# A change to a kernel

A Trainium2 kernel in raw Bass. Each change is traced through the code before it is run; then its result is given, and at the end why.

## The inputs

From the reference program:

~~~python
kernel_name = 'mk_adaln_attn_ffn_d2_seqx_r8_e5ee10'
~~~

The reference program's inputs, by name, type and shape:

~~~text
x: float32 [4, 256, 256]
fside_BxSxS_0: float32 [4, 256, 256]
cond_512: float32 [4, 64]
L0_cond_w: float32 [256]
L0_cond_u: float32 [256]
L0_attn_Wq: float32 [3072, 256]
L0_attn_Wk: float32 [3072, 256]
L0_attn_Wv: float32 [2048, 256]
L0_attn_Wo: float32 [256, 2048]
L0_cond2_w: float32 [256]
L0_cond2_u: float32 [256]
L0_ffn_w1: float32 [1024, 256]
L0_ffn_b1: float32 [1024]
L0_ffn_gamma: float32 [1024]
L0_ffn_beta: float32 [1024]
L0_ffn_w2: float32 [256, 1024]
L0_ffn_b2: float32 [256]
L1_cond_w: float32 [256]
L1_cond_u: float32 [256]
L1_attn_q_a_w: float32 [192, 256]
L1_attn_q_a_ln_w: float32 [192]
L1_attn_q_b_w: float32 [3072, 192]
L1_attn_kv_a_w: float32 [128, 256]
L1_attn_kv_a_ln_w: float32 [64]
L1_attn_kv_b_w: float32 [4096, 64]
L1_attn_o_w: float32 [256, 2048]
L1_attn_idx_wq_b_w: float32 [2048, 192]
L1_attn_idx_wk_w: float32 [128, 256]
L1_attn_idx_kn_w: float32 [128]
L1_attn_idx_kn_b: float32 [128]
L1_attn_idx_wproj_w: float32 [16, 256]
L1_cond2_w: float32 [256]
L1_cond2_u: float32 [256]
L1_ffn_W_up: float32 [1024, 256]
L1_ffn_W_gate: float32 [1024, 256]
L1_ffn_W_down: float32 [256, 1024]
~~~

## The kernel

This version passes the check below. Parts that the changes do not touch are left out, as marked.

~~~python
from contextlib import ExitStack
import numpy as np
import concourse.bass as bass
from concourse import mybir
F32 = mybir.dt.float32
F32R = mybir.dt.float32r
BF16 = mybir.dt.bfloat16
ACT = mybir.ActivationFunctionType
ALU = mybir.AluOpType
AX = mybir.AxisListType
P = 128
B, T, C = 4, 256, 256
N = B * T
# ... lines 14 to 17 left out
DN, DR = 128, 64
# ... lines 19 to 22 left out
HALF = N // 2
MAGIC = 12582912.0
SWAP = [p ^ 16 for p in range(32)]
class Chain:
    def __init__(self, eng, sem):
        self.eng, self.sem, self.n, self.reg, self.k = eng, sem, 0, None, 0
# ... lines 29 to 37 left out
    def loop(self, reg, start, k):
        self.at, self.reg, self.k, self.start = self.n, reg, k, start
        self.n -= start * k
    def close(self, rounds):
        took = self.n + self.start * self.k - self.at
        assert took == self.k, f"the body takes {took} steps"
        self.n, self.reg = self.at + rounds * self.k, None
def pick(t, at, cols):
    if isinstance(at, int):
        return t[:, at, cols]
    return t[:, bass.ds(at, 1), cols].rearrange("p a n -> p (a n)")
def adaln_block(nc, a, out, stop=None, dbgo=None):
    ctx = ExitStack()
    def sem(name):
        return ctx.enter_context(nc.semaphore(name))
    total = nc.sbuf_usable_end
    base0 = (nc.sbuf_base + 63) // 64 * 64
    class Arena:
        def __init__(self, at):
            self.at = at
# ... lines 58 to 64 stand in the diff
        keep = Arena(base0)
        gtok = keep("gtok", [P, 3 * KC, NT, P])
        xtok = keep("xtok", [P, NT, C])
        yhi = keep("yhi", [P, KC, N], F32R)
# ... lines 69 to 78 stand in the diff
        ew = keep("ew", [P, 4 * KC])
        w1q = keep("w1q", [P, KC, F], BF16)
        w2q = keep("w2q", [P, NF, C], BF16)
        wsum = keep("wsum", [P, 8])
        wmean = keep("wmean", [P, 8])
        wrec = keep("wrec", [P, 8])
        half = keep("half", [P, 4])
        clipc = keep("clipc", [P, 2])
        m = Arena(keep.at)
        tabc = m("tabc", [P, HALF])
        tabs = m("tabs", [P, HALF])
        kt = m("kt", [P, KC, N])
        ek = m("ek", [P, KC, N])
        ekv = m("ekv", [P, KC, N])
        gbuf = [m(n, [P, HALF]) for n in ("nf", "nb", "df", "db", "euk", "dd")]
        nb, db = gbuf[1], gbuf[3]
        gg = m("gg", [P, HALF])
        wst, whi, wlo = ([m(f"{n}{x}", [P, KC, 384], F32 if n == "wst" else F32R) for x in range(2)]
                         for n in ("wst", "whi", "wlo"))
        wvst = m("wvst", [P, KC, 256])
        wvhi = m("wvhi", [P, KC, 256], F32R)
# ... lines 100 to 111 stand in the diff
        rsh = [m(f"rsh{x}", [P, HALF]) for x in range(2)]
        negm = [m(f"negm{x}", [P, 2]) for x in range(2)]
        sums = [m(f"sums{x}", [P, 2]) for x in range(2)]
        rsum = [m(f"rsum{x}", [P, 2]) for x in range(2)]
        pre = Arena(at)
        xt = pre("xt", [P, KC, N])
        y32 = pre("y32", [P, KC, N])
        gbuf2 = [pre(n + "2", [P, HALF]) for n in ("nf", "nb", "df", "db", "euk", "dd")]
        assert pre.at <= at_end
        def gate_buffers(gu, prologue=False):
            return gbuf2 if prologue and gu % 2 else gbuf
        R0 = keep.at
        e = Arena(R0 + 4096)
        wtern = [e(f"wtern{x}", [P, 2048]) for x in range(2)]
# ... lines 126 to 131 stand in the diff
        ikt = k2("ikt", [P, N])
        vl = k2("vl", [P, NT, KVR])
        iw = k2("iw", [P, NT, H])
        wabs = k2("wabs", [P, 2, H * KVR])
        wvo = k2("wvo", [P, PAIRS, C])
        at2 = k2.at
        hw = Arena(at2)("hw", [P, H, 576])
        q2 = Arena(at2)
        qrhi = q2("qrhi", [P, 2, N], F32R)
        qrlo = q2("qrlo", [P, 2, N], F32R)
        e = Arena(hw_end := at2 + H * 576 * 4)
# ... lines 143 to 151 left out
        e = Arena(hw_end)
        wfst = Arena(R0)("wfst", [P, KC, 464])
        f_ = Arena(R0 + 4096)
        wfhi = f_("wfhi", [P, KC, 464], F32R)
        wflo = f_("wflo", [P, KC, 464], F32R)
        ropec, ropes = (f_(n, [P, 2, DR]) for n in ("ropec", "ropes"))
# ... lines 158 to 168 left out
        rp = f_("rp", [P, 4, DR])
        fs = [f_(f"fs{x}", [P, 32]) for x in range(2)]
        assert f_.at <= R0 + 32 * 1024, f_.at - R0
        i1 = Arena(R0 + 32 * 1024)
        tabc1, tabs1 = (i1(n, [P, HALF]) for n in ("tabc1", "tabs1"))
# ... lines 174 to 176 left out
        assert i1.at <= R0 + 42 * 1024, i1.at - R0
        i1 = Arena(R0)
        tabc2, tabs2 = (i1(n, [P, HALF]) for n in ("tabc2", "tabs2"))
        it1 = [i1(f"it{x}", [P, HALF]) for x in range(2)]
        ish = [i1(f"ish{x}", [P, HALF]) for x in range(2)]
        acc = i1("acc", [P, NT, T])
        ust = i1("ust", [P, 2048])
        assert i1.at <= R0 + 32 * 1024, i1.at - R0
        i2 = Arena(q2.at)
        iq = [i2(f"iq{x}", [P, N]) for x in range(2)]
        rl = [i2(f"rl{x}", [P, 384]) for x in range(4)]
        top8 = i2("top8", [P, NT, 8])
        biasb = i2("biasb", [P, NT, T], BF16)
        causb = i2("causb", [P, 2, T], BF16)
        p1 = [i2(f"p1{x}", [P, 384]) for x in range(2)]
        pt1 = [i2(f"pt1{x}", [P, 384]) for x in range(2)]
        ot1 = i2("ot1", [P, N])
        negm1 = [i2(f"negm1{x}", [P, 2]) for x in range(2)]
        sums1 = [i2(f"sums1{x}", [P, 2]) for x in range(2)]
# ... lines 196 to 201 stand in the diff
        silu = [j1(f"silu{x}", [P, HALF]) for x in range(2)]
        h32 = [j1(f"h32{x}", [P, HALF]) for x in range(2)]
        xo = [j1(f"xo{x}", [P, 2 * C]) for x in range(2)]
# ... lines 205 to 211 stand in the diff
        out_bank = ps[7]
        up_bank, gate_bank, down_bank = ps[0:2], ps[2:4], ps[4:6]
        qturn = [ps[x][:, 0:C // 2].bitcast(BF16) for x in range(2)]
        turn2 = ps[2][:, :].bitcast(BF16)
        ffn1 = [[ps[3], ps[4]], [ps[5], ps[6]]]
        ffn2 = [ps[7], ps[7]]
        fturn, fproj, fout = ps[0:2], ps[2:4], ps[4:6]
# ... lines 219 to 225 left out
        s_euk, s_scan, s_dd, s_sums, s_gg, s_gused = (sem(n) for n in (
# ... lines 227 to 230 left out
        s_chunk, s_free = sem("chunk_ready"), [sem(f"chunk_bank{x}_free") for x in range(2)]
        s_qk, s_rope, s_v = sem("qk_ready"), sem("rope_ready"), sem("v_ready")
        s_shuf, s_t2 = sem("rope_swapped"), sem("rope_sin_ready")
# ... lines 234 to 239 stand in the diff
        s_pause = sem("pause")
        phase = sem("phase_done")
        in_e, in_hw, in_f, in_i, in_i2 = (sem("in_" + n) for n in ("e", "hw", "f", "i", "i2"))
        in_t0 = [sem(f"in_tern{k}") for k in range(2)]
        s_abs, s_tot, s_wscale, s_round, s_tern = (sem(n) for n in (
# ... lines 245 to 262 left out
        j_abs, j_tot, j_scale, j_round, j_tern = (sem("j_" + n) for n in ("abs", "total", "scale", "rounded", "ternary"))
# ... lines 264 to 267 left out
        def barrier(eng, k):
            eng.drain().then_inc(phase, 1)
# ... lines 270 to 308 left out
        NGATED = 6
# ... lines 310 to 332 left out
        def _(sp):
            sp.dma_start(par[:, :, :], a["par"]).then_inc(in_par, 16)
            sp.dma_start(condb[:, :, :], a["cond"]).then_inc(in_par, 16)
# ... lines 336 to 354 left out
            sp.wait_ge(s_gused, 2 * NGATED + 1)
            sp.wait_ge(s_rev, 2 * NGATED + 1)
# ... lines 357 to 421 left out
                    sp.dma_start(out[:, bass.ds(n * 4 + 2 * x, 2), :], xo[x][:, :].rearrange("p (t c) -> p t c", t=2)).then_inc(j_out[x], 16)
            for x in range(2):
                sp.wait_ge(j_out[x], 16 + 16 * NT // 4)
# ... lines 425 to 431 stand in the diff
            ch.wait()
            for t in (ident, identb):
                gp.affine_select(out=t[:, :], in_=t[:, :], compare_op=ALU.not_equal, fill=1.0, base=0,
                                 pattern=[[-1, P]], channel_multiplier=1).then_inc(s_const, 1)
            def gate_sums(gu, kcols, prologue=False):
                nf, nb, df, db, euk, dd = gate_buffers(gu, prologue)
                gp.wait_ge(s_scan, gu + 1)
                ch.did(gp.tensor_tensor(nf[:, :], nf[:, :], nb[:, :], ALU.add))
                ch.did(gp.tensor_tensor(df[:, :], df[:, :], db[:, :], ALU.add))
# ... lines 441 to 443 left out
                ch.did(gp.tensor_tensor(nf[:, :], nf[:, :], nb[:, :], ALU.add))
                gp.tensor_tensor(df[:, :], df[:, :], dd[:, :], ALU.add).then_inc(s_sums, 1)
            def split_w(x, hd):
                gp.wait_ge(s_whi, hd + 1)
                gp.tensor_tensor(wlo[x][:, :, :], wst[x][:, :, :], whi[x][:, :, :].bitcast(F32), ALU.subtract).then_inc(s_wlo, 1)
            def split_wv(i):
                gp.wait_ge(s_wvhi, i + 1)
                gp.tensor_tensor(wvlo[:, :, :], wvst[:, :, :], wvhi[:, :, :].bitcast(F32), ALU.subtract).then_inc(s_wvlo, 1)
            def rope_sin(rn):
                for w in range(2):
                    gp.wait_ge(s_shuf, rn + w + 1)
                    gp.tensor_tensor(rsh[w][:, :], rsh[w][:, :], tabs[:, :], ALU.mult).then_inc(s_t2, 1)
            gp.wait_ge(in_k, 16)
            for gu in range(2 * KC):
                bh, c = divmod(gu, KC)
                gate_sums(gu, kt[:, c, bh * HALF:(bh + 1) * HALF], True)
                if gu == 0:
                    split_w(0, 0)
                    split_wv(0)
            gp.wait_ge(in_tab, 32)
# ... lines 464 to 469 stand in the diff
                if not last:
                    split_w(0, i * 2 + 2)
                    split_wv(i + 1)
                    rope_sin(i * 4 + 4)
                if g:
                    gate_sums(i * 2 + 5, pick(kt, i % 2, slice(HALF, N)))
                if not last:
                    split_w(1, i * 2 + 3)
            pairs(gp, body, ch, 8)
            barrier(gp, 1)
            if stop == 1:
                return
            ch.step(gp.memset(wabs[QR - P:P, 1, :], 0.0))
            gp.wait_ge(in_e, 64)
            def steps(t, x, on):
                if on(1):
                    gp.wait_ge(e_ve, t)
                    gp.tensor_tensor(sm[1 - x][:, 9:10], sm[1 - x][:, 8:9], half[:, 0:1], ALU.pow).then_inc(e_rstd, 1)
                if on(2):
                    gp.tensor_tensor(xb[x][:, :], pick(xtok, t - 2, slice(0, C)), b2b[:, :], ALU.add).then_inc(e_xb, 1)
                if on(1):
                    gp.wait_ge(e_z, t)
                    ch.step(gp.tensor_tensor(hb[1 - x][:, :], hb[1 - x][:, :], gamb[:, :], ALU.mult))
                    gp.tensor_tensor(hb[1 - x][:, :], hb[1 - x][:, :], betb[:, :], ALU.add).then_inc(e_beta, 1)
# ... lines 494 to 497 left out
            gp.tensor_tensor(wflo[:, :, :], wfst[:, :, :], wfhi[:, :, :].bitcast(F32), ALU.subtract).then_inc(f_wlo, 1)
            barrier(gp, 2)
            def fsteps(t, x, on):
                if on(1):
                    gp.wait_ge(f_bn, t)
                    gp.tensor_tensor(fs[1 - x][:, 12:15], fs[1 - x][:, 8:11], half[:, 0:3], ALU.pow).then_inc(f_rstd, 1)
            skewed(gp, fsteps)
            def split_q(n, x):
                gp.wait_ge(q_whi, n + 1)
                gp.tensor_tensor(wilo[x][:, :, :], wi[x][:, :, :], wihi[x][:, :, :].bitcast(F32), ALU.subtract).then_inc(q_wlo, 1)
            split_q(0, 0)
            split_q(1, 1)
            barrier(gp, 3)
            if stop == 25:
# ... lines 512 to 517 stand in the diff
                                 pattern=[[0, B], [-1, T]], channel_multiplier=1).then_inc(i_init, 1)
                gp.affine_select(out=causb[:, qt, :], in_=causb[:, qt, :], compare_op=ALU.is_ge, fill=-1e9, base=qt * P,
                                 pattern=[[-1, T]], channel_multiplier=1).then_inc(i_init, 1)
            def rope_q(n, x, w, tab, first=False):
# ... lines 522 to 525 left out
                gp.tensor_tensor(iq[x][:, w * HALF:(w + 1) * HALF], ish[w][:, :], it1[w][:, :], ALU.add).then_inc(q_ready, 1)
# ... lines 527 to 550 left out
            for k in range(3):
                gp.wait_ge(j_clip, 2 * k + 2)
                gp.tensor_scalar(wt[k][:, :], uround[:, :], -1.0, 1.0, ALU.mult, ALU.add).then_inc(j_tern, 1)
# ... lines 554 to 561 left out
            with gp.Fori(0, 2) as n:
                for f in range(NF):
                    gp.wait_ge(j_hhi, n * NF + (f + 1))
                    gp.tensor_tensor(hlo[:, f, :], h32[f % 2][:, :], hhi[:, f, :].bitcast(F32), ALU.subtract).then_inc(j_hlo, 1)
        @block.scalar
        def _(act):
# ... lines 568 to 580 left out
            def split_w(x, hd):
                act.wait_ge(in_w[x], (hd - x) * 8 + 16)
                act.wait_ge(s_wused, hd + 1)
                act.activation(whi[x][:, :, :], wst[x][:, :, :], ACT.Copy).then_inc(s_whi, 1)
            def split_wv(i):
                act.wait_ge(in_wv, i * 16 + 16)
                act.wait_ge(s_wvused, i + 1)
                act.activation(wvhi[:, :, :], wvst[:, :, :], ACT.Copy).then_inc(s_wvhi, 1)
            def copy_chunk(g, bank, dst, done, scale=1.0, src=None):
                act.wait_ge(s_chunk, g + 1)
                src = chunk_bank[bank][:, :] if src is None else src
                act.activation(dst, src, ACT.Copy, scale=scale).then_inc(done, 1)
                act.drain().then_inc(s_free[bank], 1)
            QS = DN ** -0.5
            def qkv_chunk(g, bank, x, kind, w):
                if kind == "q":
                    copy_chunk(g, bank, qn[x][:, w * HALF:(w + 1) * HALF], s_qk, QS)
                elif kind == "k":
# ... lines 599 to 604 stand in the diff
                    last = act.activation(pr[par_][:, q, :], score_bank[par_][:, q * T:(q + 1) * T], ACT.Exp,
                                          bias=negm[par_][:, q:q + 1], accum_out=sums[par_][:, q:q + 1])
                last.then_inc(s_exp, 1)
            def upper_y(gu):
                bh, c = divmod(gu, KC)
                cols = slice(bh * HALF, (bh + 1) * HALF)
                act.wait_ge(s_y, gu + 1)
                act.activation(yhi[:, c, cols], y32[:, c, cols], ACT.Copy).then_inc(s_yhi, 1)
# ... lines 613 to 629 left out
                first_chunk(n)
            upper_y(2)
            first_chunk(3)
# ... lines 633 to 641 stand in the diff
                for src, r in ((ekv, nb), (ek, db)):
                    act.activation(r[:, :], pick(src, ci, slice(bh * HALF, (bh + 1) * HALF)), ACT.Copy)
                act.drain().then_inc(s_rev, 1)
            gate_copy(4, 0, 0)
            def ternary_abs(k):
# ... lines 647 to 649 left out
                act.activation(wround[:, :], wtern[k][:, :], ACT.Abs, accum_out=wsum[:, k:k + 1]).then_inc(s_abs, 1)
            def ternary_round(k):
# ... lines 652 to 655 left out
                act.activation(wround[:, :], wtern[k][:, :], ACT.Copy, bias=MAGIC, scale=wrec[:, k:k + 1]).then_inc(s_round, 1)
            def body(i, g, last):
                for h, (front, tail) in enumerate(chunks(g, last)):
                    for s in range(4):
# ... lines 660 to 671 left out
                        for kind, w in front[s]:
                            gi, bank = chunk_at(i, h, kind, w), bank_at(i, h, kind, w)
                            if kind in "qk":
                                qkv_chunk(gi, bank, 1 - h, kind, w)
# ... lines 676 to 681 stand in the diff
                            gate_copy(i * 2 + (5 + h), i % 2 if h == 0 else (i + 1) % 2, 1 - h)
                        for kind, w in tail[s]:
                            if kind == "v":
# ... lines 685 to 689 left out
            def latent_copy(n):
                act.wait_ge(s_hw, n + 1)
                bank = ps[n % 2]
                if n < 4:
                    k, g8 = n % 2, n // 2
                    rows = P if k == 0 else QR - P
                    act.activation(wabs[0:rows, k, g8 * 512:(g8 + 1) * 512], bank[0:rows, :], ACT.Copy).then_inc(s_hwc, 1)
                else:
                    act.activation(wvo[:, 2 * (n - 4):2 * (n - 4) + 2, :].rearrange("p a b -> p (a b)"), bank[:, :], ACT.Copy).then_inc(s_hwc, 1)
            def steps(t, x, on):
                if isinstance(t, int) and t == NT:
                    act.wait_ge(in_f, 16 * 7)
                    act.activation(wfhi[:, :, :], wfst[:, :, :], ACT.Copy).then_inc(f_w, 1)
                if on(0):
                    act.wait_ge(e_scale, t + 1)
                    act.activation(y[x][:, :], y[x][:, :], ACT.Copy, bias=MAGIC, scale=sm[x][:, 2:3]).then_inc(e_qm, 1)
# ... lines 706 to 708 left out
                if on(0):
                    act.wait_ge(e_qt, t + 1)
                    act.activation(yqt[x][:, :, :].rearrange("p a b -> p (a b)"), qturn[x][:, 0:C], ACT.Copy).then_inc(e_qtc, 1)
# ... lines 712 to 715 left out
                if on(2):
                    act.wait_ge(e_scale2, t - 1)
                    act.activation(hb[x][:, :], hb[x][:, :], ACT.Copy, bias=MAGIC, scale=sm[x][:, 18:19]).then_inc(e_qm2, 1)
                if on(2):
                    act.wait_ge(e_qt2, t - 1)
                    act.activation(hqt[x][:, :, :].rearrange("p a b -> p (a b)"), turn2[:, :], ACT.Copy).then_inc(e_qtc2, 1)
# ... lines 722 to 729 left out
            def fsteps(t, x, on):
                o = 1 - x
                if on(0):
                    act.activation(fsg[x][:, :], pick(xtok, t, slice(0, C)), ACT.Sigmoid).then_inc(f_sig, 1)
# ... lines 734 to 737 left out
                if on(0):
                    act.wait_ge(f_yt, t + 1)
                    act.activation(fyhi[x][:, :, :].rearrange("p a b -> p (a b)"), fturn[x][:, 0:C], ACT.Copy).then_inc(f_hi, 1)
                if on(3):
# ... lines 742 to 746 left out
                    act.drain().then_inc(f_hi2, 1)
                if on(1):
                    act.wait_ge(f_rstd, t)
                    act.activation(qrs[o][:, :], fp[o][:, 0:QR], ACT.Copy, scale=fs[o][:, 12:13]).then_inc(f_qrs, 1)
                    act.activation(pick(iw, t - 1, slice(0, H)), fp[o][:, 448:464], ACT.Copy, scale=H ** -0.5).then_inc(f_free, 1)
                    act.wait_ge(f_ki, t)
                    act.activation(pick(vl, t - 1, slice(0, KVR)), ki[o][:, 0:KVR], ACT.Copy).then_inc(f_vl, 1)
            skewed(act, fsteps)
            def split_q(n, x):
                act.wait_ge(in_q[x], (n - x) * 8 + 16)
                act.wait_ge(q_wused, n + 1)
                act.activation(wihi[x][:, :, :], wi[x][:, :, :], ACT.Copy).then_inc(q_whi, 1)
# ... lines 759 to 765 left out
            def stage_q(m, x):
                act.wait_ge(in_q[x], (m - x) * 8 + 16 + 8 * H)
                act.wait_ge(q_wlo, m + (H - 1))
                act.activation(wi[x][:, :, 0:KVR], pick_k(wabs, m), ACT.Copy).then_inc(q_abs, 1)
# ... lines 770 to 783 left out
            def weight_abs(k):
                act.wait_ge(in_u, 16 * k + 16)
                act.activation(wt[k][:, :], ust[:, :], ACT.Abs, accum_out=wsum[:, 2 + k:3 + k]).then_inc(j_abs, 1)
            def weight_round(k):
# ... lines 788 to 790 left out
                act.activation(uround[:, :], ust[:, :], ACT.Copy, bias=MAGIC, scale=wrec[:, 2 + k:3 + k]).then_inc(j_round, 1)
# ... lines 792 to 813 left out
            def turned_copy(u, x):
                act.wait_ge(a_turn, u + 1)
                act.activation(pt1[x][:, :], turn_bank[:, 0:384], ACT.Copy).then_inc(a_pt, 1)
            def out_copy(u, h, s):
                rows = slice(h * 64, h * 64 + 64)
                act.wait_ge(a_pv, u + 1)
                act.activation(ot1[rows, s * T:(s + 1) * T], pv_bank[s % 2][rows, 0:T], ACT.Copy).then_inc(a_o, 1)
# ... lines 821 to 840 left out
            for g in range(4):
                act.wait_ge(j_yt, g + 1)
                act.activation(yhi[:, :, g * T:(g + 1) * T], ps[g][:, :].rearrange("p (c n) -> p c n", c=KC), ACT.Copy).then_inc(j_hi, 1)
            with act.Fori(0, 2) as n:
                for f in range(NF + 1):
# ... lines 846 to 848 left out
                    if f > 0:
                        act.wait_ge(j_h, n * NF + f)
                        act.activation(hhi[:, f - 1, :], h32[(f - 1) % 2][:, :], ACT.Copy).then_inc(j_hhi, 1)
        @block.vector
        def _(dve):
# ... lines 854 to 858 left out
            dve.tensor_reduce(tf[:, :], condb[:, :, :], AX.X, ALU.add).then_inc(s_tf, 1)
# ... lines 860 to 887 left out
            def gate_ukmin(lc, ci, bh, bufs=gbuf):
                euk = bufs[4]
                u = par[:, 1, lc:lc + 1] if isinstance(lc, int) else par[:, 1, bass.ds(lc, 1)]
                dve.tensor_scalar(euk[:, :], pick(kt, ci, slice(bh * HALF, (bh + 1) * HALF)), u, 30.0,
                                  ALU.add, ALU.min).then_inc(s_ukmin, 1)
            def gate_dd(gu, ci, bh, bufs=gbuf):
# ... lines 894 to 896 left out
                dve.tensor_tensor(dd[:, :], euk[:, :], pick(ek, ci, s), ALU.subtract).then_inc(s_dd, 1)
# ... lines 898 to 906 left out
            def rope_front(g, bank, w):
                dve.wait_ge(s_chunk, g + 1)
                dve.tensor_tensor(rt1[w][:, :], chunk_bank[bank][:, :], tabc[:, :], ALU.mult)
                dve.stream_shuffle(rsh[w][:, :], chunk_bank[bank][:, :], SWAP).then_inc(s_shuf, 1)
                dve.drain().then_inc(s_free[bank], 1)
            def gated_y(gu):
                bh, c = divmod(gu, KC)
                dve.wait_ge(s_sig, 1)
                for b in range(2 * bh, 2 * bh + 2):
                    cs = slice(b * T, (b + 1) * T)
                    dve.scalar_tensor_tensor(y32[:, c, cs], xt[:, c, cs], gate[:, b:b + 1], y32[:, c, cs], ALU.mult, ALU.mult)
                dve.drain().then_inc(s_y, 1)
            def lower_y(gu):
                bh, c = divmod(gu, KC)
                cs = slice(bh * HALF, (bh + 1) * HALF)
                dve.wait_ge(s_yhi, gu + 1)
                dve.tensor_tensor(ylo[:, c, cs], y32[:, c, cs], yhi[:, c, cs].bitcast(F32), ALU.subtract).then_inc(s_ylo, 1)
            for gu in range(2 * KC + 2):
# ... lines 925 to 936 left out
                if 0 < gu <= 2 * KC:
                    bh, c = divmod(gu - 1, KC)
                    z = gate_buffers(gu - 1, True)
                    gate_den(gu - 1, z)
                    gate_reciprocal(0, z)
# ... lines 942 to 952 stand in the diff
                                  AX.X, ALU.max, negate=True).then_inc(s_negmax, 1)
            def normalise(u, par_):
                dve.wait_ge(s_exp, u + 1)
                ch.step(dve.reciprocal(rsum[par_][:, :], sums[par_][:, :]))
# ... lines 957 to 966 stand in the diff
                dve.wait_ge(s_tot, 1)
                for k in range(2):
                    ch.step(dve.tensor_scalar(wmean[:, k:k + 1], ps[7][:, k:k + 1], 1.0 / (C * F), 1e-5, ALU.mult, ALU.max))
                    dve.reciprocal(wrec[:, k:k + 1], wmean[:, k:k + 1]).then_inc(s_wscale, 1)
            def ternary_clip(k):
                dve.wait_ge(s_round, k + 1)
                ch.step(dve.tensor_scalar(wround[:, :], wround[:, :], -MAGIC, 1.0, ALU.add, ALU.min))
                dve.tensor_scalar((w1q, w2q)[k][:, :, :].rearrange("p a b -> p (a b)"), wround[:, :], -1.0, None, ALU.max).then_inc(s_tern, 1)
            def body(i, g, last):
                for h, (front, tail) in enumerate(chunks(g, last)):
                    rn = i * 4 + (2 + 2 * h)
                    ropes = ("r", 0) in front[0]
                    for s in range(4):
# ... lines 980 to 985 left out
                        if ropes and s == 0:
# ... lines 987 to 990 left out
                        if more:
                            normalise(u + 1, (s + 1) % 2)
# ... lines 993 to 1000 stand in the diff
                                dve.wait_ge(s_chunk, chunk_at(i, h, kind, w) + 1)
                                xs = xtok[:, 2 * w:2 * w + 2, :].rearrange("p a b -> p (a b)")
                                dve.tensor_tensor(xs, chunk_bank[bank][:, :], xs, ALU.add).then_inc(s_x1, 1)
                                dve.drain().then_inc(s_free[bank], 1)
# ... lines 1005 to 1008 left out
                        if g:
# ... lines 1010 to 1015 left out
                            if s == 2:
                                gate_reciprocal(1)
                                dve.wait_ge(s_gused, i * 2 + (1 + h))
# ... lines 1019 to 1024 left out
            def quant_scale(src, s_, at, done):
                ch.step(dve.tensor_reduce(s_[:, at:at + 1], src, AX.X, ALU.max, apply_absolute_value=True))
                ch.step(dve.tensor_scalar(s_[:, at + 1:at + 2], s_[:, at:at + 1], 1e-5, 1.0 / 127.0, ALU.max, ALU.mult))
                dve.reciprocal(s_[:, at + 2:at + 3], s_[:, at + 1:at + 2]).then_inc(done, 1)
# ... lines 1029 to 1035 left out
            def steps(t, x, on):
                o = 1 - x
                if on(0):
                    dve.wait_ge(e_sig, t + 1)
                    ch.step(gated(y[x][:, :], pick(sga, t, slice(0, C)), t, 0, tile_batch(t), 0))
# ... lines 1041 to 1048 left out
                if on(0):
                    dve.wait_ge(e_qm, t + 1)
                    dve.tensor_scalar(yq[x][:, :], y[x][:, :], -MAGIC, None, ALU.add).then_inc(e_q, 1)
                if on(1):
# ... lines 1053 to 1058 left out
                    dve.tensor_scalar(sm[o][:, 8:9], sm[o][:, 7:8], 1e-5, None, ALU.add).then_inc(e_ve, 1)
                if on(3):
# ... lines 1061 to 1063 left out
                    dve.scalar_tensor_tensor(pick(xtok, t - 3, slice(0, C)), ffn2[o][:, 0:C], sm[o][:, 19:20], xb[o][:, :],
                                             ALU.mult, ALU.add).then_inc(e_x2, 1)
# ... lines 1066 to 1071 left out
                if on(2):
                    dve.wait_ge(e_qm2, t - 1)
                    dve.tensor_scalar(hq[x][:, :], hb[x][:, :], -MAGIC, None, ALU.add).then_inc(e_q2, 1)
# ... lines 1075 to 1080 left out
            def fsteps(t, x, on):
# ... lines 1082 to 1085 left out
                if on(1):
# ... lines 1087 to 1096 left out
                    dve.tensor_scalar(s_[:, 10:11], s_[:, 3:4], 1e-6, None, ALU.add).then_inc(f_bn, 1)
                if on(0):
                    dve.wait_ge(f_hi, t + 1)
                    dve.tensor_tensor(fylo[x][:, :, :].rearrange("p a b -> p (a b)"), fturn[x][:, 0:C],
                                      fyhi[x][:, :, :].rearrange("p a b -> p (a b)").bitcast(F32), ALU.subtract).then_inc(f_lo, 1)
# ... lines 1102 to 1108 left out
                if on(1):
# ... lines 1110 to 1125 left out
                    dve.tensor_tensor(rb, r4[2], r4[3], ALU.add).then_inc(f_ki, 1)
# ... lines 1127 to 1137 left out
            def accumulate(n, s):
                dve.wait_ge(i_relu, n * 4 + (s + 5))
                dve.wait_ge(i_acc, n * 8 + (2 * s + 2))
                for q, (cols, width) in enumerate(((slice(0, P), P), (slice(P, 384), T))):
                    tt = 2 * s + q
                    wcol = iw[:, tt, n:n + 1] if isinstance(n, int) else iw[:, tt, bass.ds(n, 1)]
                    dve.scalar_tensor_tensor(acc[:, tt, 0:width], rl[s][:, cols], wcol, acc[:, tt, 0:width],
                                             ALU.mult, ALU.add).then_inc(i_acc, 1)
# ... lines 1146 to 1165 left out
            for r in range(TOPK // 8):
# ... lines 1167 to 1172 left out
                if r % 3 == 0:
                    k = r // 3
                    c0 = slice(2 + k, 3 + k)
                    dve.wait_ge(j_tot, k + 1)
# ... lines 1177 to 1182 left out
            def negmax1(u, x):
# ... lines 1184 to 1187 left out
                dve.drain().then_inc(a_negmax, 1)
# ... lines 1189 to 1195 left out
            def add_out(i, w):
                dve.wait_ge(a_out, i * 4 + (w + 1))
                xs = xtok[:, 2 * w:2 * w + 2, :].rearrange("p a b -> p (a b)")
                dve.tensor_tensor(xs, out_bank[:, :], xs, ALU.add).then_inc(a_x, 1)
# ... lines 1200 to 1227 left out
            for g in range(4):
                dve.wait_ge(j_hi, g + 1)
                cols = slice(g * T, (g + 1) * T)
                dve.tensor_tensor(ylo[:, :, cols], ps[g][:, :].rearrange("p (c n) -> p c n", c=KC),
                                  yhi[:, :, cols].bitcast(F32), ALU.subtract).then_inc(j_lo, 1)
            dve.sem_inc(j_x, 1)
            with dve.Fori(0, 2) as n:
# ... lines 1235 to 1240 left out
                for x in range(2):
# ... lines 1242 to 1244 left out
                    dve.scalar_tensor_tensor(xo[x][:, :], down_bank[x][:, :], wmean[:, 4:5], xs, ALU.mult, ALU.add).then_inc(j_x, 1)
        @block.tensor
        def _(pe):
            pe.sem_inc(s_free[0], 1)
            pe.sem_inc(s_free[1], 1)
            pe.sem_inc(s_gused, 1)
            pe.wait_ge(s_const, 2)
            PASSES = ((whi, yhi), (wlo, yhi), (whi, ylo))
            def project(g, bank, uses, x, kind, w, pair=None):
                pe.wait_ge(s_free[bank], uses + 1)
                out_ = chunk_bank[bank]
                if kind in "qkr":
                    mt = "qkr".index(kind)
                    n = 0
                    for c in range(KC):
                        for wt, yt in PASSES:
                            last = pe.matmul(out_[:, :], wt[x][:, c, mt * P:(mt + 1) * P], yt[:, c, w * HALF:(w + 1) * HALF],
# ... lines 1262 to 1272 left out
                elif kind == "o":
                    for j in range(2):
                        tt = 2 * w + j
                        for h in range(2):
                            wh = pick(wo, pair * 2 + h, slice(0, C))
                            last = pe.matmul(out_[:, j * 256:(j + 1) * 256], ot[:, h, tt * P:(tt + 1) * P], wh,
                                             start=(h == 0), stop=(h == 1))
                else:
                    for q in range(4):
                        last = pe.transpose(out_[:, q * P:(q + 1) * P], gg[:, q * P:(q + 1) * P], ident[:, :])
                last.then_inc(s_chunk, 1)
            def scores(u, hd, x, b):
                pe.wait_ge(s_qk, hd * 4 + (2 if b < 2 else 4))
                pe.wait_ge(s_rope, hd * 2 + (1 if b < 2 else 2))
                bank = score_bank[b % 2]
                for q in range(2):
# ... lines 1289 to 1295 stand in the diff
                for k in range(2):
                    for q in range(2):
                        last = pe.transpose(turn_bank[:, k * T + q * P:k * T + (q + 1) * P],
                                            pr[par_][:, q, k * P:(k + 1) * P], ident[:, :])
# ... lines 1300 to 1309 left out
            for n, (kind, w) in enumerate(FIRST_CHUNKS):
                pe.wait_ge(s_ylo, KC * (w if kind in "rqk" else w // 2) + KC)
                if n == 8:
                    pe.drain().then_inc(s_wused, 1)
                    scores(0, 0, 0, 0)
                project(n, n % 2, n // 2, 0, kind, w)
            pe.drain().then_inc(s_wvused, 1)
# ... lines 1317 to 1323 stand in the diff
                        if h == 1:
                            pe.wait_ge(s_wvlo, i + 2)
                    for s in range(4):
# ... lines 1327 to 1332 left out
                        for kind, w in front[s]:
# ... lines 1334 to 1338 left out
                            if kind == "g":
                                pe.drain().then_inc(s_gused, 1)
                            if (kind, w) == ("k", 1):
                                pe.drain().then_inc(s_wused, 1)
                        pv(u, i, h, s)
                        for kind, w in tail[s]:
# ... lines 1345 to 1347 left out
                            if (kind, w) == ("v", 3):
                                pe.drain().then_inc(s_wvused, 1)
# ... lines 1350 to 1353 left out
            def latent_products(n):
# ... lines 1355 to 1357 left out
                bank = ps[n % 2]
                if n < 4:
                    k, g8 = n % 2, n // 2
                    rows = P if k == 0 else QR - P
                    for j in range(8):
                        hd = 8 * g8 + j
                        last = pe.matmul(bank[0:rows, j * 64:(j + 1) * 64], hw[:, hd, k * P:k * P + rows], hw[:, hd, QR:QR + 64],
# ... lines 1365 to 1428 left out
            def project_q(n, x, w, first=False):
# ... lines 1430 to 1432 left out
                cols = slice(w * HALF, (w + 1) * HALF)
# ... lines 1434 to 1439 left out
                if w == 1:
                    pe.drain().then_inc(q_wused, 1)
            def index_scores(n, x, s):
                pe.wait_ge(q_ready, n * 2 + (1 if s < 2 else 2))
                pe.wait_ge(i_relu, n * 4 + (s + 1))
                bank = iscore[s]
                pe.matmul(bank[:, 0:P], iq[x][:, s * T:s * T + P], ikt[:, s * T:s * T + P], start=True, stop=True)
                pe.matmul(bank[:, P:384], iq[x][:, s * T + P:(s + 1) * T], ikt[:, s * T:(s + 1) * T], start=True,
# ... lines 1448 to 1463 left out
            def scores1(u, n, x, s, first=False):
# ... lines 1465 to 1467 left out
                bank = score_bank[s % 2]
                for q, (c0, width) in enumerate(((0, P), (P, T))):
                    pe.matmul(bank[:, c0:c0 + width], iq[x][:, s * T + q * P:s * T + (q + 1) * P], kct[:, s * T:s * T + width],
                              start=True, stop=False)
                    last = pe.matmul(bank[:, c0:c0 + width], identb[:, :], biasb[:, 2 * s + q, 0:width], start=False, stop=True)
# ... lines 1473 to 1479 stand in the diff
                bank = pv_bank[s % 2]
                pe.matmul(bank[rows, 0:T], vl[:, 2 * s, :], pt1[s % 2][:, 0:T], start=True, stop=False)
                pe.matmul(bank[rows, P:T], vl[:, 2 * s + 1, :], pt1[s % 2][:, T:384], start=False, stop=True).then_inc(a_pv, 1)
            def attention_body(i, first, last):
                for h in range(2):
                    n = i * 2 + (H + h)
                    for s in range(4):
# ... lines 1487 to 1495 left out
                        for c, cols in enumerate((slice(0, P), slice(P, T), slice(T, 384))):
                            t_ = pe.transpose(turn_bank[:, c * P:(c + 1) * P], p1[s % 2][:, cols], ident[:, :])
# ... lines 1498 to 1506 left out
            def project_out(i, w):
# ... lines 1508 to 1510 left out
                for j in range(2):
                    tt = 2 * w + j
                    last = pe.matmul(out_bank[:, j * C:(j + 1) * C], ot1[:, tt * P:(tt + 1) * P], pick(wvo, i, slice(0, C)),
# ... lines 1514 to 1642 left out
~~~

## The check

Each version is built for the chip and then run in the instruction-level simulator with its race detector on. The run must end, and the outputs must be finite and agree with the reference within bounds. A version can fail by a data race, a semaphore race, a deadlock, NaN or inf, wrong values, a read of memory that it has not written, or a refusal by the build. The simulator fills memory that was never written with NaN and refuses most reads of bytes that still belong to an earlier tile.

## Change 1, to the kernel above

~~~diff
--- before.py
+++ after.py
@@ -58,7 +58,7 @@
         def __call__(self, name, shape, dt=F32):
             size = int(np.prod(shape[1:])) * (2 if dt == BF16 else 4)
             t = nc.alloc_sbuf_tensor_at(name, shape, dt, offset=self.at)
-            self.at += (size + 63) // 64 * 64
+            self.at += (size + 31) // 32 * 32
             assert self.at <= total, (name, self.at, total)
             return t
     with ctx:
@@ -69,10 +69,8 @@
         ylo = keep("ylo", [P, KC, N], F32R)
         ident = keep("ident", [P, P])
         identb = keep("identb", [P, P], BF16)
-        ones = keep("ones", [P, P])
         par = keep("par", [P, 2, 4 * KC])
         decay = keep("decay", [P, 4 * KC, B])
-        condb = keep("condb", [P, B, 64])
         tf = keep("tf", [P, B])
         dfac = keep("dfac", [P, B])
         gate = keep("gate", [P, B])
@@ -100,12 +98,15 @@
         wvlo = m("wvlo", [P, KC, 256], F32R)
         wo = m("wo", [P, H, C])
         at = m.at
-        qn, kn, qr, kr = ([None, m(f"{n}1", [P, N])] for n in ("qn", "kn", "qr", "kr"))
+        qn, kn = ([None, m(f"{n}1", [P, N])] for n in ("qn", "kn"))
+        qr, kr = ([None, m(f"{n}1", [P, N], F32R)] for n in ("qr", "kr"))
         ot = m("ot", [P, 2, N])
         pt = [m(f"pt{x}", [P, 2, T]) for x in range(2)]
         at_end = m.at
-        for n, t in (("qn", qn), ("kn", kn), ("qr", qr), ("kr", kr)):
-            t[0] = m(f"{n}0", [P, N])
+        for n, t, dt in (("qn", qn, F32), ("kn", kn, F32), ("qr", qr, F32R), ("kr", kr, F32R)):
+            t[0] = m(f"{n}0", [P, N], dt)
+        rlow = m("rlow", [P, N], F32R)
+        condb = Arena(m.at)("condb", [P, B, 64])
         v = m("v", [P, NT, 256])
         pr = [m(f"pr{x}", [P, 2, T]) for x in range(2)]
         rt1 = [m(f"rt{x}", [P, HALF]) for x in range(2)]
@@ -126,6 +127,7 @@
         wround = e("wround", [P, 2048])
         b1b, gamb, betb = (e(n, [P, F]) for n in ("b1b", "gamb", "betb"))
         b2b = e("b2b", [P, C])
+        ones0 = e("ones0", [P, P])
         assert e.at <= R0 + 42 * 1024
         k2 = Arena(R0 + 42 * 1024)
         kct = k2("kct", [P, N])
@@ -196,6 +198,7 @@
         rsum1 = [i2(f"rsum1{x}", [P, 2]) for x in range(2)]
         wt = [i2(f"wt{k}", [P, 2048], F32R) for k in range(3)]
         uround = i2("uround", [P, 2048])
+        ones1 = i2("ones1", [P, P])
         j1 = Arena(R0)
         jsg = j1("jsg", [P, NT, C])
         jy = j1("jy", [P, NT, C])
@@ -205,7 +208,7 @@
         j2 = Arena(R0 + 48 * 1024)
         hhi = j2("hhi", [P, NF, HALF], F32R)
         hlo = j2("hlo", [P, NF, HALF], F32R)
-        assert j2.at <= i2.at - 4 * 8192 and j1.at <= R0 + 48 * 1024
+        assert j2.at <= i2.at - 4 * 8192 - 512 and j1.at <= R0 + 48 * 1024
         ps = [ctx.enter_context(nc.psum_tensor(f"ps{i}", [P, 512], F32)) for i in range(8)]
         chunk_bank, score_bank, turn_bank, pv_bank = ps[0:2], ps[2:4], ps[4], ps[5:7]
         iscore = ps[2:6]
@@ -234,6 +237,7 @@
         s_scores, s_negmax, s_exp, s_norm = (sem(n) for n in ("scores_ready", "negmax_ready", "exp_ready", "probs_ready"))
         s_turn, s_pt, s_pv, s_o = (sem(n) for n in ("probs_turned", "pt_ready", "pv_ready", "o_ready"))
         s_x1 = sem("x1_added")
+        s_rsum, s_rhi, s_ones = sem("rope_summed"), sem("rope_upper"), sem("ones_ready")
         s_gtok = sem("gtok_ready")
         s_rev = sem("backward_sources_copied")
         s_out = sem("stored")
@@ -425,7 +429,7 @@
         @block.gpsimd
         def _(gp):
             ch = Chain(gp, pch)
-            for t, val in ((ident, 0.0), (identb, 0.0), (ones, 1.0), (half, -0.5)):
+            for t, val in ((ident, 0.0), (identb, 0.0), (half, -0.5)):
                 ch.did(gp.memset(t[:, :], val))
             ch.did(gp.memset(clipc[:, 0:1], 1.0 - MAGIC))
             ch.did(gp.memset(clipc[:, 1:2], 2.0))
@@ -464,6 +468,9 @@
             rope_sin(0)
             split_w(1, 1)
             def body(i, g, last):
+                if last:
+                    gp.wait_ge(s_gused, 2 * NGATED + 1)
+                    gp.memset(ones0[:, :], 1.0).then_inc(s_ones, 1)
                 rope_sin(i * 4 + 2)
                 if g:
                     gate_sums(i * 2 + 4, pick(kt, i % 2, slice(0, HALF)))
@@ -512,6 +519,7 @@
                 return
             ch.did(gp.memset(acc[:, :, :], 0.0))
             ch.did(gp.memset(causb[:, :, :], 0.0))
+            gp.memset(ones1[:, :], 1.0).then_inc(s_ones, 1)
             ch.wait()
             for qt in range(2):
                 gp.affine_select(out=acc[:, qt::2, :], in_=acc[:, qt::2, :], compare_op=ALU.is_ge, fill=-3e38, base=qt * P,
@@ -599,6 +607,17 @@
                     copy_chunk(g, bank, kn[x][:, w * HALF:(w + 1) * HALF], s_qk)
                 else:
                     copy_chunk(g, bank, v[:, 2 * w:2 * w + 2, :].rearrange("p a b -> p (a b)"), s_v)
+            def rope_upper(rn, x, w):
+                act.wait_ge(s_rsum, rn + w + 1)
+                s = slice(w * HALF, (w + 1) * HALF)
+                lo, hi = slice(0, DR), slice(DR, P)
+                act.activation(qr[x][lo, s], rt1[w][lo, :], ACT.Copy)
+                act.activation(kr[x][hi, s], rt1[w][hi, :], ACT.Copy)
+                if x == 0:
+                    act.activation(qr[x][hi, s], rt1[w][lo, :], ACT.Copy)
+                else:
+                    act.activation(kr[x][lo, s], rt1[w][hi, :], ACT.Copy)
+                act.drain().then_inc(s_rhi, 1)
             def exps(u, par_):
                 act.wait_ge(s_negmax, u + 1)
                 for q in range(2):
@@ -633,9 +652,11 @@
             first_chunk(4)
             upper_y(3)
             split_w(1, 1)
+            rope_upper(0, 0, 0)
             for n in range(5, FIRST):
                 first_chunk(n)
                 if n == 7:
+                    rope_upper(0, 0, 1)
                     exps(0, 0)
             def gate_copy(gu, ci, bh):
                 act.wait_ge(s_sums, gu)
@@ -676,6 +697,8 @@
                             if kind == "g":
                                 dst = gtok[:, bass.ds(i, 1), 4 * h:4 * h + 4, :].rearrange("p l t n -> p (l t) n")
                                 copy_chunk(gi, bank, dst, s_gtok, src=chunk_bank[bank][:, :].rearrange("p (t n) -> p t n", t=4))
+                        if s in (1, 2) and not (last and h == 1):
+                            rope_upper(i * 4 + (2 + 2 * h), 1 - h, s - 1)
                         act.wait_ge(s_pv, u + 1)
                         act.activation(ot[:, h, s * T:(s + 1) * T], pv_bank[s % 2][:, 0:T], ACT.Copy).then_inc(s_o, 1)
                         if g and s == 3:
@@ -942,11 +965,18 @@
                     gate_reciprocal(1, z)
                     ch.step(gate_factor(y32[:, c, bh * HALF:(bh + 1) * HALF], z))
                     gated_y(gu - 1)
-            def rope_back(rn, x, w):
+            def rope_back(rn, w):
                 dve.wait_ge(s_t2, rn + w + 1)
+                dve.tensor_tensor(rt1[w][:, :], rt1[w][:, :], rsh[w][:, :], ALU.add).then_inc(s_rsum, 1)
+            def rope_lower(rn, x, w):
+                dve.wait_ge(s_rhi, rn + w + 1)
                 s = slice(w * HALF, (w + 1) * HALF)
-                dve.tensor_tensor(qr[x][0:DR, s], rt1[w][0:DR, :], rsh[w][0:DR, :], ALU.add)
-                dve.tensor_tensor(kr[x][0:DR, s], rt1[w][DR:P, :], rsh[w][DR:P, :], ALU.add).then_inc(s_rope, 1)
+                lo, hi = slice(0, DR), slice(DR, P)
+                q_lower = rlow[hi, s] if x == 0 else qr[x][hi, s]
+                k_lower = kr[x][lo, s] if x == 0 else rlow[lo, s]
+                dve.tensor_tensor(q_lower, rt1[w][lo, :], qr[x][lo, s].bitcast(F32), ALU.subtract)
+                dve.tensor_tensor(k_lower, rt1[w][hi, :], kr[x][hi, s].bitcast(F32), ALU.subtract)
+                dve.drain().then_inc(s_rope, 1)
             def negmax(u, par_):
                 dve.wait_ge(s_scores, u + 1)
                 dve.tensor_reduce(negm[par_][:, :], score_bank[par_][:, :].rearrange("p (q k) -> p q k", q=2),
@@ -957,10 +987,12 @@
                 for q in range(2):
                     last = dve.tensor_scalar(pr[par_][:, q, :], pr[par_][:, q, :], rsum[par_][:, q:q + 1], None, ALU.mult)
                 last.then_inc(s_norm, 1)
-            rope_back(0, 0, 0)
+            rope_back(0, 0)
             rope_front(5, 1, 1)
+            rope_lower(0, 0, 0)
+            rope_back(0, 1)
             negmax(0, 0)
-            rope_back(0, 0, 1)
+            rope_lower(0, 0, 1)
             normalise(0, 0)
             dve.wait_ge(in_wo, 32)
             def ternary_scales():
@@ -993,8 +1025,10 @@
                         if ropes and s == 0:
                             rope_front(chunk_at(i, h, "r", 1), bank_at(i, h, "r", 1), 1)
                         if ropes and s == 1:
-                            rope_back(rn, 1 - h, 0)
-                            rope_back(rn, 1 - h, 1)
+                            rope_back(rn, 0)
+                            rope_back(rn, 1)
+                        if ropes and s >= 2:
+                            rope_lower(rn, 1 - h, s - 2)
                         for kind, w in front[s] + tail[s]:
                             if kind == "o":
                                 bank = bank_at(i, h, kind, w)
@@ -1289,7 +1323,9 @@
                     qs = slice(b * T + q * P, b * T + (q + 1) * P)
                     ks = slice(b * T, (b + 1) * T)
                     pe.matmul(bank[:, q * T:(q + 1) * T], qn[x][:, qs], kn[x][:, ks], start=True, stop=False)
-                    last = pe.matmul(bank[:, q * T:(q + 1) * T], qr[x][0:DR, qs], kr[x][0:DR, ks], start=False, stop=True)
+                    pe.matmul(bank[:, q * T:(q + 1) * T], qr[x][:, qs], kr[x][:, ks], start=False, stop=False)
+                    low = (rlow[DR:P, qs], kr[x][DR:P, ks]) if x == 0 else (qr[x][0:DR, qs], rlow[0:DR, ks])
+                    last = pe.matmul(bank[:, q * T:(q + 1) * T], low[0], low[1], start=False, stop=True)
                 last.then_inc(s_scores, 1)
             def turn(u, par_):
                 pe.wait_ge(s_norm, u + 1)
@@ -1317,7 +1353,8 @@
             def body(i, g, last):
                 if last:
                     pe.wait_ge(s_abs, 2)
-                    pe.matmul(ps[7][:, 0:2], ones[:, :], wsum[:, 0:2], start=True, stop=True).then_inc(s_tot, 1)
+                    pe.wait_ge(s_ones, 1)
+                    pe.matmul(ps[7][:, 0:2], ones0[:, :], wsum[:, 0:2], start=True, stop=True).then_inc(s_tot, 1)
                 for h, (front, tail) in enumerate(chunks(g, last)):
                     if not (last and h == 1):
                         pe.wait_ge(s_wlo, i * 2 + (2 + h))
@@ -1473,7 +1510,8 @@
                 last.then_inc(q_scores, 1)
             for k in range(3):
                 pe.wait_ge(j_abs, k + 1)
-                pe.matmul(out_bank[:, 2 + k:3 + k], ones[:, :], wsum[:, 2 + k:3 + k], start=True, stop=True).then_inc(j_tot, 1)
+                pe.wait_ge(s_ones, 2)
+                pe.matmul(out_bank[:, 2 + k:3 + k], ones1[:, :], wsum[:, 2 + k:3 + k], start=True, stop=True).then_inc(j_tot, 1)
             scores1(0, H, 0, 0, True)
             def pv1(u, h, s):
                 rows = slice(h * 64, h * 64 + 64)
~~~

### Trace

1. Hunks, in order.
 - Arena: rounding of each SBUF size goes from 64 to 32 bytes.
 - keep: `ones` and `condb` leave.
 - m: `qr`, `kr` become F32R; `rlow` [P, N] F32R is added; `condb` returns at `Arena(m.at)`, over `v`.
 - e: `ones0`. i2: `ones1`. j2 assert: 512 bytes more.
 - Semaphores `s_rsum`, `s_rhi`, `s_ones`.
 - gp: memset of `ones` removed; `ones0` set in the last body behind `s_gused`; `ones1` set after barrier 3.
 - act: `rope_upper` added, called in the prologue and at s = 1, 2.
 - dve: `rope_back` sums in place; `rope_lower` added, called in the prologue and at s = 2, 3.
 - pe: three score matmuls per q; the two totals use `ones0`, `ones1` and wait on `s_ones`.

2. Space. The code gives KC=2, NT=8, H=16 (two groups of eight heads), F=1024 (`wtern` holds 2048 = KC*F).
 keep: gtok 24576; xtok, yhi, ylo 24576; ident 512, identb 256, par 64, decay 128; tf, dfac, gate, ew 128; w1q, w2q 8192; five small tiles 160. Sum 58592.
 m: tables to gg 43008; w tiles 18432; wv tiles 6144; wo 16384; first q/k set 16384; ot 8192; pt 4096; second set 16384; rlow 4096; v 8192; pr 4096; rt1 4096; rsh 4096; six small 192. Sum 153792.
 Total 212384 plus base0. The Trainium skill (SBUF) gives about 208 KiB usable, 212992 bytes, so 608 remain for base0. The old total was 210304. The value of `nc.sbuf_base` is not printed; a small base fits.

3. Other regions. e spans R0+4096 with 16K+8K+12K+1K+0.5K = 37.5K, ending at R0+41.5K, within the 42K assert. i2 ends near R0+146.5K, below the m peak at R0+150.2K. j2 ends at R0+80K against an i2 end minus 32K minus 512, about R0+114K. `pre` needs 28K and `at..at_end` is 16K+8K+4K = 28K, unchanged. The 32-byte steps satisfy the element alignment rule.

4. Does `condb` under `v` lose data? DMA fills it at the start, and `dve.tensor_reduce(tf..., condb...)` reads it and increments `s_tf`. `v` is written by ACT from a v chunk, which needs `s_chunk`, hence PE's `s_ylo`, hence DVE's `lower_y` after that reduce. The pre arena stops at `at_end`, below `condb`. Ordered for the printed readers.

5. `ones0` lies at R0+41K..41.5K. gg occupies R0+40K..42K. gg's reader is the PE transpose, and `pe.drain().then_inc(s_gused, 1)` follows it. With one initial increment and 2*6 gate chunks, 13 is the count after the last read; gp waits for `2 * NGATED + 1` = 13. Neither `b2b` (ending at 41K) nor the other e tiles cover it. PE waits `s_ones` 1 before reading. Gated bodies come before the last, so the gp wait needs nothing from the last body.

6. `ones1` is set after gp's barrier 3 and counts `s_ones` to 2; PE waits for 2. Both increments are by gp in program order, and the first was consumed by PE in an earlier phase. It sits past `uround`, disjoint from i2's other tiles. The removed `ch.did(memset ones)` shortens gp's chain by one, counted by Chain itself; the new memsets do not use `ch`, so `pairs(gp, body, ch, 8)` still sees its 8 steps.

7. Algebra. x=0: ACT writes qr lo = qhi, qr hi = qhi, kr hi = khi; DVE writes kr lo = klo and rlow hi = qlo. The 128-row product gives qhi·klo + qhi·khi; `rlow[DR:P]` with `kr[DR:P]` gives qlo·khi. x=1: qr = [qhi; qlo], kr = [khi; khi], giving qhi·khi + qlo·khi; `qr[0:DR]` with `rlow[0:DR]` gives qhi·klo. Only qlo·klo is dropped. Every row read has a writer, and all are written as F32R.

8. Operands. In `rope_lower` both inputs start at partition 0, or both at 64, so the Vector two-quadrant hazard is absent. ACT moves rows 0-63 to 64-127 and back with separate input and output start partitions; the old DVE code shifted 64 to 0 in the same way. PE's 64-row operands both start at 64 or both at 0, legal row positions. The bank group keeps one `start=True` per q column range, q by q, so no open sum is cleared.

9. Prologue order. DVE: rope_back w0 (s_rsum 1), rope_front(5), rope_lower w0, rope_back w1 (2), negmax, rope_lower w1. ACT: rope_upper w0 after split_w(1,1), then chunks 5..7, then rope_upper w1, exps. First ACT wait: s_rsum 1 needs s_t2 1, from gp after s_shuf 1; ACT's upper_y(3) is already issued, so DVE's gate loop can end. rope_front(5) needs bank 1 freed by chunk 3, already done. rope_lower w0 gets s_rhi 1 and gives s_rope 1; PE scores(0) at n == 8 needs exactly 1. ACT's second wait needs s_rsum 2, issued by DVE before negmax. No cycle.

10. Body, i=0, h=0, rn=2, x=1. gp's rope_sin(2) brings s_t2 to 4; DVE at s=1 raises s_rsum to 3 and 4. ACT at s=1 waits 3, at s=2 waits 4; s_rhi becomes 3 and 4. DVE at s=2 waits 3, at s=3 waits 4; s_rope becomes 3, 4. Scores of head 1 need 3 for b<2 and 4 after. `normalise(u + 1)` shows scores run one ahead: b=0 is wanted at s=3, after rope_lower at s=2; b=2 at the next half's s=1. In h=1, rn=4, x=0, same pattern. A middle trip, i=3, h=1: rn=16, waits 17 and 18, matching 2 per head. Last: i=7, h=0 has rn=30 and ends at 32; h=1 is skipped by `not (last and h == 1)` on ACT and, as `chunks` is unprinted, by `ropes` on DVE, where the gp code also has no rope_sin.

11. Does ACT's s=1 wait stall DVE? DVE at s=1 first needs exps(u+1); the chunk loop's printed place for `rope_upper` is after the front chunks. The exps call is in left-out lines 660 to 671, ahead of it. Nothing printed in DVE's s=0 needs ACT's later s=1 work. The gate lines there are left out.

12. Is `rlow` overwritten while the current head's b=3 scores read it? At s=2 of h=0 DVE writes `rlow[lo]` (x=1) while head 0 reads `rlow[DR:P]`. Halves alternate, and the same half's earlier scores end before the negmax that precedes on DVE. qr and kr sets alternate by x, their last readers passing s_scores to DVE before s_rsum releases ACT. qr1/kr1 over y32: y32's readers finished before PE's s_ylo.

13. rt1 reuse: the next rope_front follows rope_lower on DVE, which waited for ACT's drained s_rhi. rope_lower's RAW on rt1 passes through s_rsum and s_rhi. PE sees ACT's writes through s_rhi, DVE and the drained s_rope. These chains close the WAR and RAW questions.

14. Weighing. No fault is established. The riskiest new access is the shared `rlow`, closed by the x choice in `q_lower`/`k_lower`. The residual risks are the 608 spare bytes and unseen gate and phase lines. A pass is forecast.

Verdict before the run: it passes the check (chance of passing: 80 in 100).

### Result

The version passed the check.

## Why change 1 passed

A near version deadlocked:

~~~text
DeadlockException: Deadlock detected!
simulate(): machine quiescent with 26 timeline(s) still parked — deadlock:
  core 0 I-1378: parked on SemWait { wait: SyncWait { sync_type: semaphore, id: 142, ant_name: Some("negmax_ready"), wait_mode: sem_ge_imm, wait_value: Some(58), wait_reg: None }, receive_overhead_ns: 8 }
  core 0 I-2847: parked on SemWait { wait: SyncWait { sync_type: semaphore, id: 141, ant_name: Some("scores_ready"), wait_mode: sem_ge_imm, wait_value: Some(58), wait_reg: None }, receive_overhead_ns: 7 }
[cut]
~~~

From that version to this one:

~~~diff
--- before.py
+++ after.py
@@ -469,4 +469,7 @@
             split_w(1, 1)
             def body(i, g, last):
+                if last:
+                    gp.wait_ge(s_gused, 2 * NGATED + 1)
+                    gp.memset(ones0[:, :], 1.0).then_inc(s_ones, 1)
                 rope_sin(i * 4 + 2)
                 if g:
@@ -480,7 +483,4 @@
                 if not last:
                     split_w(1, i * 2 + 3)
-                if last:
-                    gp.wait_ge(s_gused, 2 * NGATED + 1)
-                    gp.memset(ones0[:, :], 1.0).then_inc(s_ones, 1)
             pairs(gp, body, ch, 8)
             barrier(gp, 1)
~~~

The easiest place to break is where `ones0` is filled. PE's last body waits for `s_abs` 2 and then runs `pe.wait_ge(s_ones, 1)`, before any projection or score of that body, so gp must signal `s_ones` without needing anything PE does later there. In the passing version gp's last body begins with `gp.wait_ge(s_gused, 2 * NGATED + 1)`, that is 13: one initial increment and 12 gate chunks, all from earlier bodies. The memset follows, then `rope_sin(i * 4 + 2)`.

The near version put that wait and memset at the end of the body. There `rope_sin(30)` comes first and needs `s_shuf` 31 and 32 from DVE's `rope_front`, which needs rope chunks that PE projects only after `s_ones`. So gp waits for DVE, DVE for PE and PE for gp.

The message fits. With i=7, units 56 to 63 belong to the last body. DVE is parked on `scores_ready` 58 and ACT on `negmax_ready` 58, both for unit 57, whose scores PE never issues. The PE and gp entries are cut from the message; those waits are likely. The rule, from the code: an in-order queue's signal must not stand behind a wait that its own waiter feeds only after its wait for that signal.

On a chip. No chip run of this version is shown, and a pass in the simulator leaves that open.

The trace in hindsight. The forecast was right. Step 5 came nearest: it found that the count of 13 needs nothing from the last body. It did not note that the memset also stands before `rope_sin`, which is what the near version lost, and step 14 named `rlow` as the riskiest access instead. The recount confirms 58592, 153792, 212384 and 210304 bytes, and `rn` 30 in the last body. Step 11 rested on left-out lines for the place of `exps`, and step 13 partly on the unprinted `rope_front` of the first half. The result settles, for the simulator, the 608 spare bytes of step 2 and the unseen gate and phase lines.

To carry over. When a constant's memset moves into a loop body and another engine waits for it at the top of the same body, check that no earlier wait on the writer's queue depends on work the waiting engine does after that wait.
